# A change to a kernel

A Trainium2 kernel in raw Bass. Each change is traced through the code before it is run; then its result is given, and at the end why.

## The inputs

From the reference program:

~~~python
kernel_name = 'mk_xattn_ffn_d1_seqx_r8_3459d7'
~~~

The reference program's inputs, by name, type and shape:

~~~text
x: float32 [4, 256, 256]
ctx_512: float32 [4, 64, 64]
L0_xattn_Wq: float32 [2048, 256]
L0_xattn_w_kc_q: float32 [16, 128, 192]
L0_xattn_w_kc_kv: float32 [16, 128, 64]
L0_xattn_W_qr: float32 [16, 192, 64]
L0_xattn_W_kr: float32 [16, 64, 64]
L0_xattn_Wo: float32 [256, 2048]
L0_ffn_router_weight: float32 [64, 256]
L0_ffn_e_bias: float32 [64]
L0_ffn_w_gate: float32 [64, 256, 88]
L0_ffn_w_up: float32 [64, 256, 88]
L0_ffn_w_down: float32 [64, 88, 256]
L0_ffn_sh_gate: float32 [256, 88]
L0_ffn_sh_up: float32 [256, 88]
L0_ffn_sh_down: float32 [88, 256]
~~~

## The kernel

This version passes the check below. Parts that the changes do not touch are left out, as marked.

~~~python
import concourse.bass as bass
from concourse import mybir
from contextlib import ExitStack
P = 128
BATCH, SEQ, DIM = 4, 256, 256
TOK = BATCH * SEQ
TILES = TOK // P
TPB = SEQ // P
KEYS, DC = 64, 64
HEADS, HK, DQ, RK = 16, 128, 192, 64
PAIRS = HEADS // 2
QC = 2
QP = DQ // QC
CH = DIM // P
EXP, GRP, EPG = 64, 8, 8
TOPG, TOPK, FF = 4, 8, 88
CAP = 128
SCALE = 2.5
EPS = 1e-5
OUTS = 4
NSUM = 3
BIG = 3.0e38
PICKED = 2048.0
FAR = CAP - PICKED
NOROW = 2.0 * EXP * CAP
ROW = DIM + EXP + 4
C_NUM = DIM + EXP
C_IDENT = 0
C_KEY = C_IDENT + P
C_TOK = C_KEY + EXP
C_COS = C_TOK + TILES
C_SIN = C_COS + DC
C_TRI = C_SIN + DC
C_ALL = C_TRI + P
def program(nc, a, out, dbg):
    f32, f16, u32 = mybir.dt.float32, mybir.dt.float16, mybir.dt.uint32
    ALU, ACT, AX = mybir.AluOpType, mybir.ActivationFunctionType, mybir.AxisListType
    ctx = ExitStack()
    with ctx:
        def sb(name, shape, dt=f32):
            return ctx.enter_context(nc.sbuf_tensor(name, shape, dt))
        def sem(name):
            return ctx.enter_context(nc.semaphore(name))
        xe_table = nc.dram_tensor("xe_table", (EXP * CAP, ROW), f32, kind="Internal").ap()
        sums = [nc.dram_tensor(f"sums{s}", (TOK + CAP, DIM), f32, kind="Internal").ap() for s in range(NSUM)]
# ... lines 46 to 49 left out
        bd = sb("bd", [P, BATCH, 2, KEYS])
        g_sb = sb("g_sb", [P, CH, BATCH, PAIRS, P])
        v_sb = sb("v_sb", [P, BATCH, PAIRS, DIM])
        region = sb("region", [P, 26624])
# ... lines 54 to 56 left out
        def view(base, off, *dims):
            n = 1
            for d in dims:
                n *= d
            ap = base[:, off:off + n]
            if len(dims) == 2:
                ap = ap.rearrange("p (a b) -> p a b", b=dims[1])
            if len(dims) == 3:
                ap = ap.rearrange("p (a b c) -> p a b c", b=dims[1], c=dims[2])
            if len(dims) == 4:
                ap = ap.rearrange("p (a b c d) -> p a b c d", b=dims[1], c=dims[2], d=dims[3])
            return ap
# ... lines 69 to 76 left out
        c_sb = view(region, 20480, PAIRS, DIM)
        f_sb = view(region, 22528, PAIRS, DIM)
# ... lines 79 to 83 left out
        WG = EPG * CH * 2 * FF
        WD = EPG * DIM
        WSLOTS = 4
# ... lines 87 to 94 left out
        XS = 3
# ... lines 96 to 100 left out
        YS = 4
# ... lines 102 to 104 left out
        at = [0]
        def take(*dims):
            n = 1
            for d in dims:
                n *= d
            v = view(small, at[0], *dims)
            at[0] += n
            return v
        rmax, rsum = take(2, HEADS), take(2, HEADS)
        stats, mv = take(TILES, 6), take(TILES, 2)
        veps, lnv, rs0, rs1, rstd = take(TILES), take(TILES), take(TILES), take(TILES), take(TILES)
        ebias = take(EXP)
        el, sc = take(EXP), take(EXP)
        s0 = take(EXP + 1)
        pair = take(GRP, EPG * (EPG - 1) // 2)
        gsum = take(2 * GRP)
        top4 = take(2 * 8)
        msk = take(EXP)
        rep = take(EXP + 1)
        top8, key8 = take(8), take(TOPK)
        wsum = take(TILES)
        key, keys = take(EXP), take(EXP)
        shw = view(region, 25536, 2 * CH, FF)
        shd = view(region, 24064, DIM)
        rw = view(region, 25216, CH, EXP)
        pick16 = region[:, 24320:24576].bitcast(f16).rearrange("p (t e) -> p t e", e=EXP)
        assert at[0] <= 2048
        rows8 = sb("rows8", [P, TILES * TOPK], u32)
        ident = const[:, C_IDENT:C_IDENT + P]
        bank = [ctx.enter_context(nc.psum_tensor(f"bank{i}", [P, 512], f32)) for i in range(8)]
        names = ("ld_const ld_x ld_ctx ld_wqr0 ld_wqr1 ld_wkr ld_wkcq0 ld_wkcq1 ld_wq ld_wkv ld_wo ld_router ld_sh ld_empty "
                 "filled zeroed ctx_roped bd_zero zero_ok num_ok prep_mm prep_act prep_dve stats1 rstd1 hn1 "
                 "scores nmax expd probs pt pt_sb attn x_ok stats2 rstd2 hn2 "
                 "hn2T hn2T_sb logits elog pick slot_read rows weights spread "
                 "sh_gu sh_act sh_h sh_dn sh_added "
                 "tx xt_ok gu silu h th ht_ok dn y_ok "
                 "added outd d_chain a_chain small_ok").split()
        S = {n: sem(n) for n in names}
        s_w = [sem(f"ld_expert{s}") for s in range(WSLOTS)]
        s_xe = [[sem(f"ld_rows{s}_{hf}") for hf in range(2)] for s in range(XS)]
        s_sum = [sem(f"summed{s}") for s in range(NSUM)]
        s_acc = [[sem(f"ld_sums{s}_{q}") for q in range(OUTS)] for s in range(NSUM)]
        def sums_after(m, s):
            return 16 * ((m - s + NSUM - 1) // NSUM)
        block = ctx.enter_context(nc.Block())
        TPV = 2 * PAIRS
        items = ([("K", 0)] + [("A", n) for n in range(2)] + [("E", n) for n in range(2)]
                 + [("C", n) for n in range(4)] + [("G", n) for n in range(8)]
                 + [("H", n) for n in range(4)] + [("G", n) for n in range(8, 16)]
                 + [("F", n) for n in range(4)] + [("V", n) for n in range(TPV)])
        NI = len(items)
        NV = NI - TPV
        bank_of = [n % 8 if n < NV else 4 + (n - NV) % 4 for n in range(NI)]
        by_act = [n < 9 and it[0] != "C" or n % 2 == 0 for n, it in enumerate(items[:NV])]
        by_act += [j % 3 == 0 for j in range(TPV)]
        def out_by(n):
            a = sum(by_act[:n + 1])
            return a, n + 1 - a
        def last_of(kind):
            return max(n for n, it in enumerate(items) if it[0] == kind)
        def move_out(eng, kind, j, n, copy, done):
            b = bank[bank_of[n]]
            if kind == "K":
                eng.wait_ge(S["bd_zero"], 1)
                src = b[:, 0:256].rearrange("p (b k) -> p b k", b=BATCH)
                copy(bd[0:DC, :, 0, :], src[0:DC])
                copy(bd[DC:P, :, 1, :], src[DC:P]).then_inc(done, 1)
            if kind == "A":
                copy(a_sb[:, 4 * j:4 * j + 4, :], b[:, :].rearrange("p (a k) -> p a k", a=4)).then_inc(done, 1)
            if kind == "E":
                copy(e_sb.rearrange("p (a b) d -> p a b d", b=2)[:, :, j, :],
                     b[:, :].rearrange("p (a d) -> p a d", a=PAIRS)).then_inc(done, 1)
            if kind == "C":
                copy(c_sb[:, 2 * j:2 * j + 2, :], b[:, :].rearrange("p (a m) -> p a m", a=2)).then_inc(done, 1)
            if kind == "F":
                copy(f_sb[:, 2 * j:2 * j + 2, :], b[:, :].rearrange("p (a m) -> p a m", a=2)).then_inc(done, 1)
            if kind == "H":
                copy(hnT[:, :, 2 * j * P:(2 * j + 2) * P],
                     b[:, :].rearrange("p (c m) -> p c m", c=CH)).then_inc(done, 1)
            if kind == "G":
                copy(g_sb[:, j % 2, :, j // 2, :], b[:, :].rearrange("p (b k) -> p b k", b=BATCH)).then_inc(done, 1)
            if kind == "V":
                copy(v_sb[:, 2 * (j % 2):2 * (j % 2) + 2, j // 2, :],
                     b[:, :].rearrange("p (b m) -> p b m", b=2)).then_inc(done, 1)
        @block.sync
        def _(sp):
            sp.dma_start(ctx_sb[:, :, :], a["ctx"]).then_inc(S["ld_ctx"], 16)
            sp.dma_start(const[:, :], a["const"]).then_inc(S["ld_const"], 16)
            for j in range(2):
                hs = slice(8 * j, 8 * j + 8)
                sp.dma_start(wqr[0:QP, hs, :, :], a["wqr"][:, hs, :, :]).then_inc(S[f"ld_wqr{j}"], 16)
                sp.dma_start(wkcq[0:QP, hs, :, :], a["wkcq"][:, hs, :, :]).then_inc(S[f"ld_wkcq{j}"], 16)
            sp.dma_start(wkr[:, :, :], a["wkr"]).then_inc(S["ld_wkr"], 16)
# ... lines 198 to 206 left out
            for i in range(EPG):
                sp.dma_start(xe_table[i * GRP * CAP:(i + 1) * GRP * CAP, :].rearrange("(s g) m -> s g m", g=GRP),
                             empty.unsqueeze(1).to_broadcast([P, GRP, ROW])).then_inc(S["filled"], 16)
            sp.wait_ge(S["zero_ok"], 1)
            for s in range(NSUM):
                sp.dma_start(sums[s].rearrange("(t p) m -> p t m", p=P),
                             zeros.unsqueeze(1).to_broadcast([P, TILES + 1, DIM])).then_inc(S["zeroed"], 16)
            def load_weights(n):
                i, pr = n // 4, n % 4
                s, gs = i % WSLOTS, slice(2 * pr, 2 * pr + 2)
                sp.dma_start(wgu_sb[s][:, gs], a["wgu"][i, :, gs]).then_inc(s_w[s], 16)
                sp.dma_start(wdn_sb[s][0:FF, gs], a["wdn"][i, :, gs]).then_inc(s_w[s], 16)
            def load_rows(i, hf):
                src = xe_table[i * GRP * CAP:(i + 1) * GRP * CAP, :].rearrange("(s g) m -> s g m", g=GRP)
                sp.dma_start(xe[i % XS][:, 4 * hf:4 * hf + 4, :],
                             src[:, 4 * hf:4 * hf + 4, :]).then_inc(s_xe[i % XS][hf], 16)
            sp.wait_ge(S["prep_mm"], NI)
            sp.dma_start(shd[0:FF, :], a["shd"]).then_inc(S["ld_sh"], 16)
            for n in range(3 * 4):
                load_weights(n)
            sp.wait_ge(S["attn"], TILES)
            for n in range(3 * 4, 4 * 4):
                load_weights(n)
            sp.wait_ge(S["spread"], 16 * TILES * TOPK)
            for i in range(XS):
                for hf in range(2):
                    load_rows(i, hf)
            LAG = 3
            for n in range(EXP // 2):
                if n + 4 * WSLOTS < EXP // 2:
                    sp.wait_ge(S["dn"], n + 1)
                    load_weights(n + 4 * WSLOTS)
                m = n - LAG
                if m >= 0 and m % 2 and m // 4 + XS < GRP:
                    for s in range(NSUM):
                        sp.wait_ge(s_sum[s], sums_after(2 * m + 2, s))
# ... lines 243 to 245 left out
            for q in range(OUTS):
                ts = slice(q * TILES // OUTS, (q + 1) * TILES // OUTS)
                for s in range(NSUM):
                    sp.dma_start(acc[s][:, ts, :],
                                 sums[s][0:TOK, :].rearrange("(t p) m -> p t m", p=P)[:, ts, :]).then_inc(s_acc[s][q], 16)
            for q in range(OUTS):
                ts = slice(q * TILES // OUTS, (q + 1) * TILES // OUTS)
                sp.wait_ge(S["added"], NSUM * (q + 1))
                sp.dma_start(out.rearrange("(t p) m -> p t m", p=P)[:, ts, :], x[:, ts, :]).then_inc(S["outd"], 16)
            sp.wait_ge(S["outd"], 16 * OUTS)
        @block.tensor
        def _(pe):
            mm, tr = nc.tensor.matmul, nc.tensor.transpose
            def settle(n):
                act, dve = out_by(n)
                pe.wait_ge(S["prep_act"], act)
                if dve:
                    pe.wait_ge(S["prep_dve"], dve)
            def scores(t):
                if t >= 2:
                    pe.wait_ge(S["expd"], t - 1)
                for half in range(2):
                    for c in range(CH):
                        last = mm(bank[2 * (t % 2) + half][:, :], hnT[:, c, t * P:(t + 1) * P],
                                  g_sb[:, c, t // TPB, 4 * half:4 * half + 4, :].rearrange("p a b -> p (a b)"),
                                  start=(c == 0), stop=(c == CH - 1))
                last.then_inc(S["scores"], 1)
            pe.wait_ge(S["ld_const"], 16)
            seen = set()
            for n, (kind, j) in enumerate(items):
                b = bank[bank_of[n]]
                if n == NV:
                    settle(NV - 1)
                    scores(0)
                if n == NV + 4:
                    scores(1)
                if n >= 8:
                    settle(n - 8 if n < NV + 4 else n - 4)
                first = kind not in seen
                seen.add(kind)
                if kind == "K":
                    pe.wait_ge(S["ctx_roped"], 1)
                    for c in range(2):
                        last = tr(b[:, c * P:(c + 1) * P], kvr[:, c, :], ident)
                if kind == "A":
                    pe.wait_ge(S[f"ld_wqr{j}"], 16)
                    pe.wait_ge(S[f"ld_wkcq{j}"], 16)
                    for q in range(4):
                        for c in range(QC):
                            for h2 in range(2):
                                h = 8 * j + 2 * q + h2
                                last = mm(b[h2 * RK:(h2 + 1) * RK, q * HK:(q + 1) * HK], wqr[0:QP, h, c, :],
                                          wkcq[0:QP, h, c, :], start=(c == 0), stop=(c == QC - 1))
                if kind == "E":
                    if first:
                        pe.wait_ge(S["ld_wkr"], 16)
# ... lines 302 to 305 left out
                if kind == "C":
                    if first:
                        pe.wait_ge(S["ld_wq"], 16)
                        settle(last_of("E"))
                    for q in range(2):
                        for h2 in range(2):
                            h = 4 * j + 2 * q + h2
                            last = mm(b[h2 * DC:(h2 + 1) * DC, q * DIM:(q + 1) * DIM], e_sb[:, h, :], wq[:, h, :],
                                      start=True, stop=True)
                if kind == "F":
                    if first:
                        pe.wait_ge(S["ld_wkv"], 16)
                        pe.wait_ge(S["ld_wo"], 16)
                    for q in range(2):
                        for h2 in range(2):
                            h = 4 * j + 2 * q + h2
                            last = mm(b[h2 * DC:(h2 + 1) * DC, q * DIM:(q + 1) * DIM], wkv[:, h, :], wo[:, h, :],
                                      start=True, stop=True)
                if kind == "H":
                    pe.wait_ge(S["hn1"], 2 * j + 2)
                    for q in range(2):
                        for c in range(CH):
                            o = (c * 2 + q) * P
                            last = tr(b[:, o:o + P], hn[:, 2 * j + q, c * P:(c + 1) * P], ident)
                if kind == "G":
                    if first:
                        settle(last_of("C"))
                    p, c = j // 2, j % 2
                    last = mm(b[:, :], c_sb[:, p, c * P:(c + 1) * P],
                              bd[:, :, :, :].rearrange("p b h k -> p (b h k)"), start=True, stop=True)
                if kind == "V":
                    p, bp = j // 2, j % 2
                    for q in range(2):
                        last = mm(b[:, q * DIM:(q + 1) * DIM],
                                  bd[:, 2 * bp + q, :, :].rearrange("p h k -> p (h k)"),
                                  f_sb[:, p, :], start=True, stop=True)
                last.then_inc(S["prep_mm"], 1)
            settle(NI - 1)
            def turn_probs(t):
                pe.wait_ge(S["probs"], t + 1)
                if t:
                    pe.wait_ge(S["pt_sb"], 2 * t)
                for half in range(2):
                    for q in range(4):
                        p = 4 * half + q
                        last = tr(bank[4 + half][:, q * P:(q + 1) * P], p_sb[:, t % 2, p * P:(p + 1) * P], ident)
                    last.then_inc(S["pt"], 1)
            def attend(t, half):
                if half == 0 and t:
                    pe.wait_ge(S["x_ok"], t)
                if half == 0 and t >= 3:
                    pe.wait_ge(S["slot_read"], t - 2)
                pe.wait_ge(S["pt_sb"], 2 * t + 1 + half)
                for p in range(4 * half, 4 * half + 4):
                    last = mm(bank[6][:, 0:DIM], pt_sb[:, t % 2, p, :], v_sb[:, t // TPB, p, :],
                              start=(p == 0), stop=(p == PAIRS - 1))
                return last
            turned, routed = [0], [0]
            def bank7_read():
                if turned[0]:
                    pe.wait_ge(S["hn2T_sb"], turned[0])
                if routed[0]:
                    pe.wait_ge(S["elog"], routed[0])
            def turn_hn2(t):
                pe.wait_ge(S["hn2"], t + 1)
                bank7_read()
                for c in range(CH):
                    last = tr(bank[7][:, c * P:(c + 1) * P], hn[:, t, c * P:(c + 1) * P], ident)
                last.then_inc(S["hn2T"], 1)
                turned[0] = t + 1
            def route_logits(t):
                bank7_read()
                if t == 0:
                    pe.wait_ge(S["ld_router"], 32)
                for c in range(CH):
                    last = mm(bank[7][:, 256:256 + EXP], hnT[:, c, t * P:(t + 1) * P], rw[:, c, :],
                              start=(c == 0), stop=(c == CH - 1))
                last.then_inc(S["logits"], 1)
                routed[0] = t + 1
            def slot_numbers(t):
                pe.wait_ge(S["pick"], t + 1)
                if t >= TILES - 2:
                    pe.wait_ge(S["slot_read"], t)
                    pe.wait_ge(S["x_ok"], TILES)
                o = bank[6][:, 256:256 + EXP]
                last = mm(o, near16[:, :], pick16[:, t, :], start=True, stop=(t == 0))
                for q in range(t):
                    last = mm(o, ones16[:, :], pick16[:, q, :], start=False, stop=(q == t - 1))
                return last
            def shared_gate_up(half):
                if half == 0:
                    pe.wait_ge(S["ld_sh"], 32)
                    pe.wait_ge(S["expd"], TILES)
                pe.wait_ge(S["hn2T_sb"], 4 * half + 4)
                for gu in range(2):
                    for c in range(CH):
                        last = mm(bank[2 * half + gu][0:FF, :], shw[:, gu * CH + c, :],
                                  hnT[:, c, half * 512:(half + 1) * 512], start=(c == 0), stop=(c == CH - 1))
                last.then_inc(S["sh_gu"], 1)
            for t in range(TILES + 2):
                if t < TILES:
                    turn_probs(t)
                if t + 2 < TILES:
                    scores(t + 2)
                if t < TILES:
                    last = attend(t, 0)
                if t >= TILES:
                    shared_gate_up(t - TILES)
                if 1 <= t <= TILES:
                    turn_hn2(t - 1)
                if t < TILES:
                    last = attend(t, 1)
                if t == TILES:
                    route_logits(t - 1)
# ... lines 420 to 424 left out
            for t in range(TILES):
                if t % 4 == 0:
                    pe.wait_ge(S["sh_h"], t // 4 + 1)
                if t == 0:
                    pe.wait_ge(S["pt_sb"], 2 * TILES)
                b = bank[(4, 5, 2, 3)[t // 2]]
                last = mm(b[:, (t % 2) * DIM:(t % 2 + 1) * DIM], h_sh[0:FF, t * P:(t + 1) * P], shd[0:FF, :],
                          start=True, stop=True)
                if t % 2:
                    last.then_inc(S["sh_dn"], 1)
            def turn_rows(n):
                i, pr = n // 4, n % 4
                if pr % 2 == 0:
                    pe.wait_ge(s_xe[i % XS][pr // 2], 16 * (i // XS + 1))
                if n >= 2:
                    pe.wait_ge(S["xt_ok"], n - 1)
                for q in range(2):
                    for c in range(CH):
                        last = tr(bank[n % 2][:, (q * CH + c) * P:(q * CH + c + 1) * P],
                                  xe[i % XS][:, 2 * pr + q, c * P:(c + 1) * P], ident)
                last.then_inc(S["tx"], 1)
            def gate_up(n):
                i, pr = n // 4, n % 4
                if pr == 0:
                    pe.wait_ge(s_w[i % WSLOTS], 16 * EPG * (i // WSLOTS + 1))
                pe.wait_ge(S["xt_ok"], n + 1)
                if n >= 2:
                    pe.wait_ge(S["h"], n - 1)
                for q in range(2):
                    for c in range(CH):
                        last = mm(bank[2 + n % 2][:, q * 2 * FF:(q + 1) * 2 * FF], xt[n % 2][:, q, c, :],
                                  wgu_sb[i % WSLOTS][:, 2 * pr + q, c, :], start=(c == 0), stop=(c == CH - 1))
                last.then_inc(S["gu"], 1)
            def turn_hidden(n):
                pe.wait_ge(S["h"], n + 1)
                if n >= 2:
                    pe.wait_ge(S["ht_ok"], n - 1)
                for q in range(2):
                    last = tr(bank[4 + n % 2][0:FF, q * CAP:(q + 1) * CAP], hw[n % 2][:, q, :], ident)
                last.then_inc(S["th"], 1)
            def down(n):
                i, pr = n // 4, n % 4
                pe.wait_ge(S["ht_ok"], n + 1)
                if n >= 2:
                    pe.wait_ge(S["y_ok"], n - 1)
                for q in range(2):
                    last = mm(bank[6 + n % 2][:, q * DIM:(q + 1) * DIM], ht[n % 2][0:FF, q, :],
                              wdn_sb[i % WSLOTS][0:FF, 2 * pr + q, :], start=True, stop=True)
                last.then_inc(S["dn"], 1)
            pe.wait_ge(S["sh_added"], TILES // 2)
            pe.wait_ge(S["slot_read"], TILES)
            NP = EXP // 2
# ... lines 477 to 486 left out
        def _(act):
            A = nc.scalar.activation
            nc.scalar.preload_act_table_set("natural_log_exp_and_others")
            def copy_out(o, i):
                return A(o, i, ACT.Copy)
            def rsqrt_seed(ts, ready, n, done):
                act.wait_ge(ready, n)
                A(lnv[:, ts], veps[:, ts], ACT.Ln, scale=-2.0).then_inc(S["a_chain"], 1)
                act.wait_ge(S["a_chain"], n)
                A(rs0[:, ts], lnv[:, ts], ACT.Exp, scale=-0.5).then_inc(done, 1)
            def exp_scores(t, h0=0, h1=HEADS):
                if h0 == 0:
                    act.wait_ge(S["nmax"], t + 1)
                    if t >= 2:
                        act.wait_ge(S["pt"], 2 * (t - 1))
                for h in range(h0, h1):
                    last = A(p_sb[:, t % 2, h * KEYS:(h + 1) * KEYS],
                             bank[2 * (t % 2) + h // 8][:, h % 8 * KEYS:(h % 8 + 1) * KEYS], ACT.Exp,
                             bias=rmax[:, t % 2, h:h + 1], accum_out=rsum[:, t % 2, h:h + 1])
                if h1 == HEADS:
                    last.then_inc(S["expd"], 1)
            for n, (kind, j) in enumerate(items):
                if n == 3:
                    rsqrt_seed(slice(0, TILES), S["stats1"], 1, S["rstd1"])
                if by_act[n]:
                    act.wait_ge(S["prep_mm"], n + 1)
                    move_out(act, kind, j, n, copy_out, S["prep_act"])
                if NV + 3 <= n < NV + TPV and by_act[n]:
                    q = (n - NV) // 3 - 1
                    exp_scores(0, 4 * q, 4 * q + 4) if q < 4 else None
            exp_scores(1)
            for t in range(TILES + 1):
                if t < TILES:
                    for half in range(2):
                        act.wait_ge(S["pt"], 2 * t + half + 1)
                        if t >= 2:
                            act.wait_ge(S["attn"], t - 1)
                        A(pt_sb[:, t % 2, 4 * half:4 * half + 4, :],
                          bank[4 + half][:, :].rearrange("p (a b) -> p a b", b=P), ACT.Copy).then_inc(S["pt_sb"], 1)
                if t >= 1:
                    act.wait_ge(S["stats2"], t)
                    A(lnv[:, t - 1:t], veps[:, t - 1:t], ACT.Ln, scale=-2.0).then_inc(S["a_chain"], 1)
                    act.wait_ge(S["a_chain"], t + 1)
                    A(rs0[:, t - 1:t], lnv[:, t - 1:t], ACT.Exp, scale=-0.5).then_inc(S["rstd2"], 1)
                if t + 2 < TILES:
                    exp_scores(t + 2, 0, 8)
                if t >= 1:
                    act.wait_ge(S["hn2T"], t)
                    act.wait_ge(S["scores"], t)
                    A(hnT[:, :, (t - 1) * P:t * P], bank[7][:, 0:DIM].rearrange("p (c q) -> p c q", c=CH),
                      ACT.Copy).then_inc(S["hn2T_sb"], 1)
                if t + 2 < TILES:
                    exp_scores(t + 2, 8, 12)
                if t >= 1:
                    act.wait_ge(S["logits"], t)
                    if t >= 2:
                        act.wait_ge(S["pick"], t - 1)
                    A(el, bank[7][:, 256:256 + EXP], ACT.Exp, scale=-1.0).then_inc(S["elog"], 1)
                if t + 2 < TILES:
                    exp_scores(t + 2, 12, 16)
            for half in range(2):
                act.wait_ge(S["sh_gu"], half + 1)
                if half:
                    act.wait_ge(S["sh_h"], half)
                A(sg_sh[0:FF, :], bank[2 * half][0:FF, :], ACT.Silu).then_inc(S["sh_act"], 1)
            def rows_out(n):
                act.wait_ge(S["tx"], n + 1)
                if n >= 2:
                    act.wait_ge(S["gu"], n - 1)
                A(xt[n % 2], bank[n % 2][:, :].rearrange("p (q c s) -> p q c s", q=2, c=CH),
                  ACT.Copy).then_inc(S["xt_ok"], 1)
            def hidden_out(n):
                act.wait_ge(S["th"], n + 1)
                if n >= 2:
                    act.wait_ge(S["dn"], n - 1)
                A(ht[n % 2][0:FF], bank[4 + n % 2][0:FF, 0:2 * CAP].rearrange("p (q s) -> p q s", q=2),
                  ACT.Copy).then_inc(S["ht_ok"], 1)
            def silu(n):
                act.wait_ge(S["gu"], n + 1)
                if n >= 2:
                    act.wait_ge(S["h"], n - 1)
                A(sg[n % 2], bank[2 + n % 2][:, 0:4 * FF].rearrange("p (q u f) -> p q u f", q=2, u=2)[:, :, 0, :],
                  ACT.Silu).then_inc(S["silu"], 1)
            NP = EXP // 2
# ... lines 571 to 578 left out
        def _(dve):
            V = nc.vector
            n_chain = [0]
            def then(ins):
                n_chain[0] += 1
                ins.then_inc(S["d_chain"], 1)
                dve.wait_ge(S["d_chain"], n_chain[0])
            def mark(ins):
                n_chain[0] += 1
                ins.then_inc(S["d_chain"], 1)
                return n_chain[0]
            def after(value):
                dve.wait_ge(S["d_chain"], value)
            V.memset(bd[:, :, :, :], 0.0).then_inc(S["bd_zero"], 1)
            V.memset(zeros, 0.0).then_inc(S["zero_ok"], 1)
            V.memset(ones16[:, :], 1.0)
            V.memset(hn[:, :, C_NUM:ROW], 0.0)
# ... lines 596 to 598 left out
            then(V.memset(gsum, BIG))
            dve.wait_ge(S["ld_ctx"], 16)
            dve.wait_ge(S["ld_const"], 16)
            V.tensor_copy(near16[:, :], const[:, C_TRI:C_TRI + P])
            V.tensor_copy(hn[:, :, C_NUM].bitcast(u32), const[:, C_TOK:C_TOK + TILES])
            cosv, sinv = const[:, C_COS:C_COS + DC], const[:, C_SIN:C_SIN + DC]
            hd = DC // 2
            for c in range(2):
# ... lines 607 to 610 left out
                last = V.tensor_copy(kvr[:, c, DC:2 * DC], kvr[:, c, 0:DC])
            last.then_inc(S["ctx_roped"], 1)
            def ln_stats(t):
                then(V.bn_stats(stats[:, t, :], x[:, t, :]))
                return V.bn_aggr(mv[:, t, :], stats[:, t, :])
            def refine(ts):
                then(V.tensor_tensor(rs1[:, ts], rs0[:, ts], veps[:, ts], ALU.mult))
                then(V.tensor_tensor(rs1[:, ts], rs1[:, ts], rs0[:, ts], ALU.mult))
                then(V.scalar_tensor_tensor(rstd[:, ts], rs1[:, ts], 1.5, rs0[:, ts], ALU.add, ALU.mult))
            dve.wait_ge(S["ld_x"], 16)
            for t in range(TILES):
                last = ln_stats(t)
            then(last)
            V.tensor_scalar(veps, mv[:, :, 1], EPS, -0.5, ALU.add, ALU.mult).then_inc(S["stats1"], 1)
            dve.wait_ge(S["rstd1"], 1)
            refine(slice(0, TILES))
            for t in range(TILES):
                V.tensor_scalar(hn[:, t, 0:DIM], x[:, t, :], mv[:, t, 0:1], rstd[:, t:t + 1],
                                ALU.subtract, ALU.mult).then_inc(S["hn1"], 1)
            def softmax_max(t, half):
                if half == 0:
                    dve.wait_ge(S["scores"], t + 1)
                    if t >= 2:
                        dve.wait_ge(S["expd"], t - 1)
                last = V.tensor_reduce(rmax[:, t % 2, 8 * half:8 * half + 8],
                                       bank[2 * (t % 2) + half][:, :].rearrange("p (h k) -> p h k", h=8),
                                       AX.X, ALU.max, negate=True)
                if half == 1:
                    last.then_inc(S["nmax"], 1)
            for n, (kind, j) in enumerate(items):
                if not by_act[n]:
                    dve.wait_ge(S["prep_mm"], n + 1)
                    move_out(dve, kind, j, n, V.tensor_copy, S["prep_dve"])
                if n == NV:
                    softmax_max(0, 0)
                    softmax_max(0, 1)
                if n == NV + 4:
                    softmax_max(1, 0)
                    softmax_max(1, 1)
            heads = p_sb.rearrange("p b (h k) -> p b h k", h=HEADS)
            dve.wait_ge(S["expd"], 1)
            then(V.reciprocal(rsum[:, 0, :], rsum[:, 0, :]))
            V.tensor_tensor(heads[:, 0], heads[:, 0], rsum[:, 0, :].unsqueeze(2).to_broadcast([P, HEADS, KEYS]),
                            ALU.mult).then_inc(S["probs"], 1)
            for t in range(TILES + 3):
                at1 = t - 1 if 1 <= t <= TILES else None
                pk = t - 2 if 2 <= t < TILES + 2 else None
                pl = t - 3 if t >= 3 else None
                nm = t + 1 if t + 1 < TILES else None
                mx = t + 2 if t + 2 < TILES else None
                if t:
                    dve.wait_ge(S["attn"], t)
                if pl is not None:
                    num = bank[6][:, 256:256 + EXP]
                    q = mark(V.scalar_tensor_tensor(key, num, -float(GRP), const[:, C_KEY:C_KEY + EXP],
                                                    ALU.mult, ALU.add))
                if at1 is not None:
                    V.tensor_tensor(x[:, at1, :], x[:, at1, :], bank[6][:, 0:DIM], ALU.add).then_inc(S["x_ok"], 1)
                if pl is not None:
                    after(q)
                    V.scalar_tensor_tensor(keys, num, FAR, key, ALU.is_lt, ALU.mult).then_inc(S["slot_read"], 1)
                if pk is not None:
                    dve.wait_ge(S["elog"], pk + 1)
                    p = mark(V.tensor_scalar_add(s0[:, 0:EXP], el, 1.0))
                if at1 is not None:
                    dve.wait_ge(S["x_ok"], at1 + 1)
                    a1 = mark(V.bn_stats(stats[:, at1, :], x[:, at1, :]))
                if pk is not None:
                    after(p)
                    p = mark(V.reciprocal(s0[:, 0:EXP], s0[:, 0:EXP]))
                if pl is not None:
                    dve.wait_ge(S["slot_read"], pl + 1)
                    q = mark(V.max(key8, keys))
                if at1 is not None:
# ... lines 685 to 705 left out
                if nm is not None:
                    dve.wait_ge(S["expd"], nm + 1)
                    n = mark(V.reciprocal(rsum[:, nm % 2, :], rsum[:, nm % 2, :]))
                if pk is not None:
# ... lines 710 to 732 left out
                if at1 is not None:
                    dve.wait_ge(S["rstd2"], at1 + 1)
                    ts = slice(at1, at1 + 1)
                    a1 = mark(V.scalar_tensor_tensor(rs1[:, ts], rs0[:, ts], veps[:, ts], rs0[:, ts],
# ... lines 737 to 750 left out
                if pk is not None:
                    after(p)
                    V.tensor_single_scalar(pick16[:, pk, :], rep[:, 0:EXP], -BIG, ALU.is_equal).then_inc(S["pick"], 1)
                    then(V.scalar_tensor_tensor(s0, rep, -BIG, s0, ALU.is_equal, ALU.mult,
                                                accum_out=wsum[:, pk:pk + 1]))
# ... lines 756 to 758 left out
            for half in range(2):
                dve.wait_ge(S["sh_act"], half + 1)
                V.tensor_tensor(h_sh[0:FF, half * 512:(half + 1) * 512], sg_sh[0:FF, :], bank[2 * half + 1][0:FF, :],
                                ALU.mult).then_inc(S["sh_h"], 1)
            for j in range(TILES // 2):
                dve.wait_ge(S["sh_dn"], j + 1)
                b = bank[(4, 5, 2, 3)[j]]
                V.tensor_tensor(x[:, 2 * j:2 * j + 2, :], x[:, 2 * j:2 * j + 2, :],
                                b[:, :].rearrange("p (t m) -> p t m", t=2), ALU.add).then_inc(S["sh_added"], 1)
            def hidden(n):
                i, pr = n // 4, n % 4
                dve.wait_ge(S["silu"], n + 1)
                if n >= 2:
                    dve.wait_ge(S["th"], n - 1)
                for q in range(2):
                    g = 2 * pr + q
                    last = V.scalar_tensor_tensor(
                        hw[n % 2][:, q, :], sg[n % 2][:, q, :],
                        xe[i % XS][:, g, DIM + GRP * g + i:DIM + GRP * g + i + 1],
                        bank[2 + n % 2][:, (2 * q + 1) * FF:(2 * q + 2) * FF], ALU.mult, ALU.mult)
                last.then_inc(S["h"], 1)
            def y_out(n):
                dve.wait_ge(S["dn"], n + 1)
                for s in range(NSUM):
                    if sums_after(2 * (n - YS + 1), s) > 0:
                        dve.wait_ge(s_sum[s], sums_after(2 * (n - YS + 1), s))
                V.tensor_copy(ysb[n % YS], bank[6 + n % 2][:, :].rearrange("p (q m) -> p q m", q=2)
                              ).then_inc(S["y_ok"], 1)
            NP = EXP // 2
# ... lines 788 to 792 left out
            for q in range(OUTS):
                ts = slice(q * TILES // OUTS, (q + 1) * TILES // OUTS)
                for s in range(NSUM):
                    dve.wait_ge(s_acc[s][q], 16)
                    if s:
                        dve.wait_ge(S["added"], NSUM * q + s)
                    V.tensor_tensor(x[:, ts, :], x[:, ts, :], acc[s][:, ts, :], ALU.add).then_inc(S["added"], 1)
        @block.gpsimd
        def _(pool):
            G = nc.gpsimd
            pool.wait_ge(S["filled"], 16 * EPG)
            for t in range(TILES):
                pool.wait_ge(S["rows"], t + 1)
                pool.wait_ge(S["weights"], t + 1)
                for m in range(t * TOPK, (t + 1) * TOPK):
                    G.indirect_dma_start(
                        out=xe_table[:, :], out_offset=bass.IndirectOffsetOnAxis(ap=rows8[:, m:m + 1], axis=0),
                        in_=hn[:, t, :], in_offset=None,
                        bounds_check=EXP * CAP - 1, oob_is_err=False).then_inc(S["spread"], 16)
            pool.wait_ge(S["zeroed"], 16 * NSUM)
            for n in range(EXP // 2):
                i, pr = n // 4, n % 4
                pool.wait_ge(S["y_ok"], n + 1)
                for q in range(2):
                    m = 2 * n + q
                    s = m % NSUM
                    if m >= NSUM:
                        pool.wait_ge(s_sum[s], 16 * (m // NSUM))
                    G.indirect_dma_start(
                        out=sums[s][:, :],
                        out_offset=bass.IndirectOffsetOnAxis(
                            ap=xe[i % XS][:, 2 * pr + q, C_NUM:C_NUM + 1].bitcast(u32), axis=0),
                        in_=ysb[n % YS][:, q, :], in_offset=None, compute_op=ALU.add).then_inc(s_sum[s], 16)
def constants():
# ... lines 827 to 836 left out
    c[:, C_COS:C_COS + DC] = np.tile(cos, (P // KEYS, 1))
    c[:, C_SIN:C_SIN + DC] = np.tile(sin, (P // KEYS, 1))
    c[:, C_TRI:C_TRI + P] = np.triu(np.ones((P, P)), 1) - PICKED * np.eye(P)
    return c
def empty_row():
    import numpy as np
    r = np.zeros((P, ROW), np.float32)
    r[:, C_NUM] = (TOK + np.arange(P)).astype(np.uint32).view(np.float32)
    return r
def kernel(**inputs):
# ... lines 847 to 850 left out
    def pack(w):
        e, r, c = w.shape
        return w.reshape(GRP, EPG, r // P, P, c).transpose(1, 3, 0, 2, 4)
    gate, up = pack(v["ffn_w_gate"]), pack(v["ffn_w_up"])
    d = {
# ... lines 856 to 866 left out
        "ebias": np.tile(v["ffn_e_bias"].reshape(1, EXP), (P, 1)),
# ... lines 868 to 874 left out
    for name, arr in d.items():
        arr = np.ascontiguousarray(arr)
        arrays[f"in_{name}"] = arr
        aps[name] = nc.dram_tensor(f"in_{name}", arr.shape, mybir.dt.float32, kind="ExternalInput").ap()
    out = nc.dram_tensor("out", (TOK, DIM), mybir.dt.float32, kind="ExternalOutput").ap()
# ... lines 880 to 883 left out
~~~

## The check

Each version is built for the chip and then run in the instruction-level simulator with its race detector on. The run must end, and the outputs must be finite and agree with the reference within bounds. A version can fail by a data race, a semaphore race, a deadlock, NaN or inf, wrong values, a read of memory that it has not written, or a refusal by the build. The simulator fills memory that was never written with NaN and refuses most reads of bytes that still belong to an earlier tile. The race detector takes semaphore waits and drains, with what follows from them, as order. Queue order serves between TensorE's matmuls and transposes, except in the row-tile case below; on another engine it does not order a compute instruction's write after an earlier compute instruction's read, whatever the distance. It also counts as data races, when nothing orders them, two engines on one PSUM bank and 32-partition quadrant, reads included; two matmuls from different row tiles of one tiling mode into one bank and quadrant; and two Pool instructions in which different Q7 cores both read or both write the same 16 partitions, the cores being counted from each operand's start partition. A wait on an engine's compute instruction covers its earlier compute instructions. Most reads of SBUF or PSUM bytes last written under another tensor's name are refused, padding included.

## Change 1, to the kernel above

~~~diff
--- before.py
+++ after.py
@@ -127,13 +127,13 @@
         shw = view(region, 25536, 2 * CH, FF)
         shd = view(region, 24064, DIM)
         rw = view(region, 25216, CH, EXP)
-        pick16 = region[:, 24320:24576].bitcast(f16).rearrange("p (t e) -> p t e", e=EXP)
+        pick16 = take(TILES * EXP // 2).bitcast(f16).rearrange("p (t e) -> p t e", e=EXP)
         assert at[0] <= 2048
         rows8 = sb("rows8", [P, TILES * TOPK], u32)
         ident = const[:, C_IDENT:C_IDENT + P]
         bank = [ctx.enter_context(nc.psum_tensor(f"bank{i}", [P, 512], f32)) for i in range(8)]
         names = ("ld_const ld_x ld_ctx ld_wqr0 ld_wqr1 ld_wkr ld_wkcq0 ld_wkcq1 ld_wq ld_wkv ld_wo ld_router ld_sh ld_empty "
-                 "filled zeroed ctx_roped bd_zero zero_ok num_ok prep_mm prep_act prep_dve stats1 rstd1 hn1 "
+                 "filled zeroed late_mm late_act ctx_roped bd_zero zero_ok num_ok prep_mm prep_act prep_dve stats1 rstd1 hn1 "
                  "scores nmax expd probs pt pt_sb attn x_ok stats2 rstd2 hn2 "
                  "hn2T hn2T_sb logits elog pick slot_read rows weights spread "
                  "sh_gu sh_act sh_h sh_dn sh_added "
@@ -147,23 +147,22 @@
         def sums_after(m, s):
             return 16 * ((m - s + NSUM - 1) // NSUM)
         block = ctx.enter_context(nc.Block())
-        TPV = 2 * PAIRS
         items = ([("K", 0)] + [("A", n) for n in range(2)] + [("E", n) for n in range(2)]
-                 + [("C", n) for n in range(4)] + [("G", n) for n in range(8)]
-                 + [("H", n) for n in range(4)] + [("G", n) for n in range(8, 16)]
-                 + [("F", n) for n in range(4)] + [("V", n) for n in range(TPV)])
+                 + [("C", n) for n in range(4)] + [("G", n) for n in range(PAIRS)]
+                 + [("H", n) for n in range(4)] + [("F", n) for n in range(4)] + [("V", n) for n in range(PAIRS)])
+        late = [("G", n) for n in range(PAIRS)] + [("V", n) for n in range(PAIRS)]
+        LATE_AT = {-9: (0, 1), 0: (2, 3, 4), 1: (5, 6, 7), 2: (8, 9, 10), 3: (11, 12, 13), 4: (14, 15)}
         NI = len(items)
-        NV = NI - TPV
+        NV = NI - 4 - PAIRS
         bank_of = [n % 8 if n < NV else 4 + (n - NV) % 4 for n in range(NI)]
         by_act = [n < 9 and it[0] != "C" or n % 2 == 0 for n, it in enumerate(items[:NV])]
-        by_act += [j % 3 == 0 for j in range(TPV)]
+        by_act += [j % 3 == 0 for j in range(4 + PAIRS)]
         def out_by(n):
             a = sum(by_act[:n + 1])
             return a, n + 1 - a
         def last_of(kind):
             return max(n for n, it in enumerate(items) if it[0] == kind)
-        def move_out(eng, kind, j, n, copy, done):
-            b = bank[bank_of[n]]
+        def move_out(eng, kind, j, b, copy, done, b0=0):
             if kind == "K":
                 eng.wait_ge(S["bd_zero"], 1)
                 src = b[:, 0:256].rearrange("p (b k) -> p b k", b=BATCH)
@@ -182,10 +181,9 @@
                 copy(hnT[:, :, 2 * j * P:(2 * j + 2) * P],
                      b[:, :].rearrange("p (c m) -> p c m", c=CH)).then_inc(done, 1)
             if kind == "G":
-                copy(g_sb[:, j % 2, :, j // 2, :], b[:, :].rearrange("p (b k) -> p b k", b=BATCH)).then_inc(done, 1)
+                copy(g_sb[:, :, b0:b0 + 2, j, :], b[:, :].rearrange("p (c b k) -> p c b k", c=CH, b=2)).then_inc(done, 1)
             if kind == "V":
-                copy(v_sb[:, 2 * (j % 2):2 * (j % 2) + 2, j // 2, :],
-                     b[:, :].rearrange("p (b m) -> p b m", b=2)).then_inc(done, 1)
+                copy(v_sb[:, b0:b0 + 2, j, :], b[:, :].rearrange("p (b m) -> p b m", b=2)).then_inc(done, 1)
         @block.sync
         def _(sp):
             sp.dma_start(ctx_sb[:, :, :], a["ctx"]).then_inc(S["ld_ctx"], 16)
@@ -221,11 +219,14 @@
                 sp.dma_start(xe[i % XS][:, 4 * hf:4 * hf + 4, :],
                              src[:, 4 * hf:4 * hf + 4, :]).then_inc(s_xe[i % XS][hf], 16)
             sp.wait_ge(S["prep_mm"], NI)
+            for n in (*range(0, 4), *range(8, 12)):
+                load_weights(n)
+            sp.wait_ge(S["late_mm"], len(late))
             sp.dma_start(shd[0:FF, :], a["shd"]).then_inc(S["ld_sh"], 16)
-            for n in range(3 * 4):
+            for n in range(4, 8):
                 load_weights(n)
             sp.wait_ge(S["attn"], TILES)
-            for n in range(3 * 4, 4 * 4):
+            for n in range(12, 16):
                 load_weights(n)
             sp.wait_ge(S["spread"], 16 * TILES * TOPK)
             for i in range(XS):
@@ -261,10 +262,41 @@
                 pe.wait_ge(S["prep_act"], act)
                 if dve:
                     pe.wait_ge(S["prep_dve"], dve)
+            def fold(kind, j, b, b0):
+                for q in range(2):
+                    o = b[:, q * DIM:(q + 1) * DIM]
+                    if kind == "G":
+                        last = mm(o, c_sb[:, j, q * P:(q + 1) * P],
+                                  bd[:, b0:b0 + 2, :, :].rearrange("p b h k -> p (b h k)"), start=True, stop=True)
+                    else:
+                        last = mm(o, bd[:, b0 + q, :, :].rearrange("p h k -> p (h k)"), f_sb[:, j, :],
+                                  start=True, stop=True)
+                return last
+            turned, routed, folded = [0], [0], [0]
+            def bank7_read():
+                if turned[0]:
+                    pe.wait_ge(S["hn2T_sb"], turned[0])
+                if routed[0]:
+                    pe.wait_ge(S["elog"], routed[0])
+                if folded[0]:
+                    pe.wait_ge(S["late_act"], folded[0])
+            def fold_late(t, place):
+                if t not in LATE_AT or place >= len(LATE_AT[t]):
+                    return
+                n = LATE_AT[t][place]
+                b = bank[6 if n == 0 else 7]
+                if n > 1:
+                    bank7_read()
+                kind, j = late[n]
+                fold(kind, j, b, 2).then_inc(S["late_mm"], 1)
+                folded[0] = n + 1
             def scores(t):
                 if t >= 2:
                     pe.wait_ge(S["expd"], t - 1)
+                if t == 2 * TPB:
+                    pe.wait_ge(S["late_act"], PAIRS)
                 for half in range(2):
+                    fold_late(t - 2, half)
                     for c in range(CH):
                         last = mm(bank[2 * (t % 2) + half][:, :], hnT[:, c, t * P:(t + 1) * P],
                                   g_sb[:, c, t // TPB, 4 * half:4 * half + 4, :].rearrange("p a b -> p (a b)"),
@@ -277,7 +309,7 @@
                 if n == NV:
                     settle(NV - 1)
                     scores(0)
-                if n == NV + 4:
+                if n == NV + 6:
                     scores(1)
                 if n >= 8:
                     settle(n - 8 if n < NV + 4 else n - 4)
@@ -327,20 +359,14 @@
                         for c in range(CH):
                             o = (c * 2 + q) * P
                             last = tr(b[:, o:o + P], hn[:, 2 * j + q, c * P:(c + 1) * P], ident)
-                if kind == "G":
+                if kind in "GV":
                     if first:
-                        settle(last_of("C"))
-                    p, c = j // 2, j % 2
-                    last = mm(b[:, :], c_sb[:, p, c * P:(c + 1) * P],
-                              bd[:, :, :, :].rearrange("p b h k -> p (b h k)"), start=True, stop=True)
-                if kind == "V":
-                    p, bp = j // 2, j % 2
-                    for q in range(2):
-                        last = mm(b[:, q * DIM:(q + 1) * DIM],
-                                  bd[:, 2 * bp + q, :, :].rearrange("p h k -> p (h k)"),
-                                  f_sb[:, p, :], start=True, stop=True)
+                        settle(last_of("C" if kind == "G" else "F"))
+                    last = fold(kind, j, b, 0)
                 last.then_inc(S["prep_mm"], 1)
             settle(NI - 1)
+            fold_late(-9, 0)
+            fold_late(-9, 1)
             def turn_probs(t):
                 pe.wait_ge(S["probs"], t + 1)
                 if t:
@@ -355,17 +381,15 @@
                     pe.wait_ge(S["x_ok"], t)
                 if half == 0 and t >= 3:
                     pe.wait_ge(S["slot_read"], t - 2)
+                if half == 0 and t == 0:
+                    pe.wait_ge(S["late_act"], 1)
+                if t == 2 * TPB:
+                    pe.wait_ge(S["late_act"], 2 * PAIRS)
                 pe.wait_ge(S["pt_sb"], 2 * t + 1 + half)
                 for p in range(4 * half, 4 * half + 4):
                     last = mm(bank[6][:, 0:DIM], pt_sb[:, t % 2, p, :], v_sb[:, t // TPB, p, :],
                               start=(p == 0), stop=(p == PAIRS - 1))
                 return last
-            turned, routed = [0], [0]
-            def bank7_read():
-                if turned[0]:
-                    pe.wait_ge(S["hn2T_sb"], turned[0])
-                if routed[0]:
-                    pe.wait_ge(S["elog"], routed[0])
             def turn_hn2(t):
                 pe.wait_ge(S["hn2"], t + 1)
                 bank7_read()
@@ -407,6 +431,7 @@
                     turn_probs(t)
                 if t + 2 < TILES:
                     scores(t + 2)
+                fold_late(t, 2)
                 if t < TILES:
                     last = attend(t, 0)
                 if t >= TILES:
@@ -510,10 +535,15 @@
                     rsqrt_seed(slice(0, TILES), S["stats1"], 1, S["rstd1"])
                 if by_act[n]:
                     act.wait_ge(S["prep_mm"], n + 1)
-                    move_out(act, kind, j, n, copy_out, S["prep_act"])
-                if NV + 3 <= n < NV + TPV and by_act[n]:
-                    q = (n - NV) // 3 - 1
-                    exp_scores(0, 4 * q, 4 * q + 4) if q < 4 else None
+                    move_out(act, kind, j, bank[bank_of[n]], copy_out, S["prep_act"])
+                if n >= NV and by_act[n]:
+                    q = (n - NV) // 3
+                    exp_scores(0, 4 * q, 4 * q + 4)
+            def late_out(t, places):
+                for n in LATE_AT.get(t, ())[places]:
+                    act.wait_ge(S["late_mm"], n + 1)
+                    move_out(act, *late[n], bank[6 if n == 0 else 7], copy_out, S["late_act"], 2)
+            late_out(-9, slice(0, 2))
             exp_scores(1)
             for t in range(TILES + 1):
                 if t < TILES:
@@ -523,11 +553,13 @@
                             act.wait_ge(S["attn"], t - 1)
                         A(pt_sb[:, t % 2, 4 * half:4 * half + 4, :],
                           bank[4 + half][:, :].rearrange("p (a b) -> p a b", b=P), ACT.Copy).then_inc(S["pt_sb"], 1)
+                late_out(t, slice(0, 1))
                 if t >= 1:
                     act.wait_ge(S["stats2"], t)
                     A(lnv[:, t - 1:t], veps[:, t - 1:t], ACT.Ln, scale=-2.0).then_inc(S["a_chain"], 1)
                     act.wait_ge(S["a_chain"], t + 1)
                     A(rs0[:, t - 1:t], lnv[:, t - 1:t], ACT.Exp, scale=-0.5).then_inc(S["rstd2"], 1)
+                late_out(t, slice(1, 3))
                 if t + 2 < TILES:
                     exp_scores(t + 2, 0, 8)
                 if t >= 1:
@@ -640,11 +672,11 @@
             for n, (kind, j) in enumerate(items):
                 if not by_act[n]:
                     dve.wait_ge(S["prep_mm"], n + 1)
-                    move_out(dve, kind, j, n, V.tensor_copy, S["prep_dve"])
+                    move_out(dve, kind, j, bank[bank_of[n]], V.tensor_copy, S["prep_dve"])
                 if n == NV:
                     softmax_max(0, 0)
                     softmax_max(0, 1)
-                if n == NV + 4:
+                if n == NV + 6:
                     softmax_max(1, 0)
                     softmax_max(1, 1)
             heads = p_sb.rearrange("p b (h k) -> p b h k", h=HEADS)
~~~

### Trace

**Step 1, hunks in order.**
- `pick16` moves from `region[:, 24320:24576]` to `take(256)` in `small`.
- Two semaphores are new: `late_mm` and `late_act`.
- `items` keeps 8 G and 8 V items, and 16 more go to `late` with `LATE_AT`. NV, `by_act` and the `move_out` signature change.
- The G and V copies write `g_sb[:, :, b0:b0+2, j, :]` and `v_sb[:, b0:b0+2, j, :]`.
- SP loads weights 0-3 and 8-11 after `prep_mm`. `shd` and weights 4-7 come after `late_mm`, and 12-15 after `attn`.
- PE gains `fold` and `fold_late` (bank 6 for n=0, else bank 7), with waits in `scores` and `attend`. `scores(1)` moves to NV+6.
- ACT gains `late_out`, and the heads of `exp_scores(0)` are spread anew.
- DVE does `softmax_max(1)` at NV+6.

**Step 2, `small`.** The takes sum as follows: 64 (rmax, rsum), 64 (stats, mv), 40, 64, 128, 65, 224, 16, 16, 64, 65, 16, 8, 128. That is 962, and adding 256 gives 1218, under `assert at[0] <= 2048`. 256 fp32 words bitcast to 512 f16 are [8, 64]. DVE writes `pick16[:, pk, :]` with `pick`, and `slot_numbers(t)` waits `pick` t+1 and reads tiles 0..t only. No byte is read unwritten. The old place lay inside `f_sb` (22528 to 24576), which now lives longer, so the move is needed.

**Step 3, item numbering.** K is 0, A 1-2, E 3-4, C 5-8, G 9-16, H 17-20, F 21-24, V 25-32. NI=33, NV=33-12=21. ACT takes 21, 24, 27 and 30 of the last twelve. Items 21 to 24 use banks 4 to 7, last used by items up to 20. `settle(NV - 1)` at n=21 covers those. From n=25, `settle(n - 4)` matches the rotation over four banks. V reads all of `f_sb[:, j, :]`, and `settle(last_of("F"))` = settle(24) precedes the first V. The first G settles C.

**Step 4, first scores and the prep loops.** Could ACT and PE block each other? `scores(0)` is issued before item 21 into banks 0 and 1. DVE at n=21 does both maxima, and ACT after moving 21 waits `nmax` 1. Its heads go 0-4, 4-8, 8-12, 12-16 at n=21, 24, 27, 30, so `expd` comes once. PE issues `scores(1)` before item 27, into banks 2 and 3 (items 18 and 19, settled). DVE reaches n=27 after moving 26, and PE issued 26 before it. No cycle appears. `fold_late(-2, ...)` and `fold_late(-1, ...)` return, as those keys are absent.

**Step 5, fold shapes.** G: each q writes 256 columns, with `c_sb[:, j, q*P:...]` stationary and `bd[:, b0:b0+2]` as 2*2*64=256 moving. The bank reads as (c b k) = 2*2*128, and the destination is [P, 2, 2, 128]: three free dims, legal for both copy engines. V: q picks batch b0+q, 256 columns from `f_sb`. Together b0=0 and b0=2 cover all four batches for all eight pairs. Each matmul has start=True on its own columns, with no open group in that bank.

**Step 6, folds 0 and 1.** After `settle(NI - 1)` banks 4 to 7 are read out. Fold 0 goes to bank 6 and fold 1 to bank 7, with no wait needed. ACT copies both before `exp_scores(1)`. `attend(0, 0)` waits `late_act` 1 before bank 6 is rewritten. `turn_probs(0)` uses banks 4 and 5 only.

**Step 7, iteration 0.** PE: `turn_probs(0)`, then `scores(2)` with fold 2 (waits `late_act` 2) and fold 3 (waits 3), then fold 4 (waits 4). ACT: both `pt_sb` copies, then outs 2, 3, 4, then `exp_scores(2)`. Fold 3 needs out 2, which ACT reaches after `pt` 2, already issued. `nmax` 3 follows `scores(2)`, which ends without needing out 3. It runs through.

**Step 8, iterations 1 and 2.** Fold 5 waits `late_act` 5. Fold 6, inside `scores(3)`, waits 6, given by `late_out(1, slice(0, 1))`, which stands before `act.wait_ge(S["stats2"], t)`. So `scores(3)` never depends on DVE's `stats2`, wherever the maxima lie in the hidden DVE lines. Fold 7 waits 7, after `rstd2`, and DVE's iteration 1 needs only `attn` 1, `expd` 3, `rstd2` 1 and at most `scores` 4. At t=2 fold 8 also waits `elog` 1, if the hidden lines route tile 0 by then; ACT gives that in its iteration 1. `scores(4)` waits `late_act` 8, met after out 7.

**Step 9, iterations 3 and 4, where `elog` meets `pick`.** Fold 11 waits at most `elog` 2. ACT's second `elog` waits `pick` 1, from DVE iteration 2, which needs at most `scores` 5, `expd` 4 and `rstd2` 2. All come from PE and ACT iterations up to 2. Fold 14 likewise needs `elog` 3, `pick` 2, DVE iteration 3, at most `scores` 6. Fold 15 needs out 14, before ACT's `stats2` wait. `attend(4, 0)` waits `late_act` 16: out 15 follows `stats2` 4, from DVE iteration 4, which needs `attn` 4 (issued at t=3) and at most `scores` 7, already issued. No cycle closes.

**Step 10, bank 7.** Its writers include folds from n=2, `turn_hn2` and `route_logits`. All three call `bank7_read`, which waits on `hn2T_sb`, `elog` and `late_act` to the newest use. The Trainium skill's PSUM page makes any two engines on one bank and quadrant at once an error, reads included. Here only ACT reads bank 7, and each next PE write waits for that read. `route_logits` accumulates c=0,1 in adjacent instructions, so no fold's start flag cuts in. In bank 6 only fold 0 is added, before any `attend` group opens.

**Step 11, `g_sb` and `v_sb`.** Late copies write batches 2 and 3, while `scores` of tiles 0-3 and `attend` of 0-3 read batches 0 and 1. Tile 4 waits `late_act` 8 and 16 in turn. Later tiles inherit that order on PE.

**Step 12, SP and overlays.** `late_mm` 16 means all reads of `c_sb` and `f_sb` are done, and `shd` (24064-24320, inside `f_sb`) loads after it. Slots 0 and 2 load earlier. Their offsets are in left-out lines, so whether they miss 20480-24576 cannot be shown; the same holds for `p_sb` and `pt_sb`. Each slot still gets 4*2*16=128 on its own semaphore. SP's wait blocks nothing the folds need, provided the router load sits in the earlier hidden lines, as `rw` is loaded nowhere later in print.

**Step 13, semaphores.** `late_mm` is raised only by PE, `late_act` only by ACT, in order, and never cleared. Distinct increments cannot meet one wait.

**Step 14, weighing.** No printed line yields a fault. The riskiest new access is the late folds' reads of `c_sb` and `f_sb` beside early weight loads. It is closed in print by `sp.wait_ge(S["late_mm"], len(late))` for `shd` and slot 1, and left to unseen offsets for slots 0 and 2. The forecast is a pass; the fallback would be a data race on those overlays.

Verdict before the run: it passes the check (chance of passing: 82 in 100).

### Result

The version passed the check.

## Why change 1 passed

A near version failed with a data race:

~~~text
PsumBankConflict: PSUM bank conflict (core 0): Activation READ(bank6) and the earlier PE WRITE(bank6) both use PSUM bank 6, partitions 0-31, and nothing orders them: the earlier instruction is PE instruction #140 and engine Activation is only synchronized with PE instructions through #138.
Prior Instruction I-441 :  PE Matmult out=[dt.float32@bank6_set+256:[[512, 128], [1, 256]]] in=[dt.float32@region_set+24064:[[26624, 128], [1, 256]], dt.float32@bd_set+128:[[512, 128], [1, 128]]] start_tensor_calc=True stop_tensor_calc=True tile_size=(128, 128) tile_position=(0, 0)  update:S[prep_mm]++1
[cut]
~~~

From that version to this one:

~~~diff
--- before.py
+++ after.py
@@ -152,5 +152,5 @@
                  + [("H", n) for n in range(4)] + [("F", n) for n in range(4)] + [("V", n) for n in range(PAIRS)])
         late = [("G", n) for n in range(PAIRS)] + [("V", n) for n in range(PAIRS)]
-        LATE_AT = {-1: (0, 1), 0: (2, 3, 4), 1: (5, 6, 7), 2: (8, 9, 10), 3: (11, 12, 13), 4: (14, 15)}
+        LATE_AT = {-9: (0, 1), 0: (2, 3, 4), 1: (5, 6, 7), 2: (8, 9, 10), 3: (11, 12, 13), 4: (14, 15)}
         NI = len(items)
         NV = NI - 4 - PAIRS
@@ -366,6 +366,6 @@
                 last.then_inc(S["prep_mm"], 1)
             settle(NI - 1)
-            fold_late(-1, 0)
-            fold_late(-1, 1)
+            fold_late(-9, 0)
+            fold_late(-9, 1)
             def turn_probs(t):
                 pe.wait_ge(S["probs"], t + 1)
@@ -544,5 +544,5 @@
                     act.wait_ge(S["late_mm"], n + 1)
                     move_out(act, *late[n], bank[6 if n == 0 else 7], copy_out, S["late_act"], 2)
-            late_out(-1, slice(0, 2))
+            late_out(-9, slice(0, 2))
             exp_scores(1)
             for t in range(TILES + 1):
~~~

The easiest place to break was the clash between `LATE_AT` keys and the `t - 2` that `scores` passes to `fold_late`. The code calls `scores(0)` and `scores(1)` during prep, which gives -2 and -1. With `LATE_AT = {-9: (0, 1), 0: ...}` neither key exists, so folds 0 and 1 are issued only by the explicit calls after `settle(NI - 1)`. Each then raises `late_mm` once.

In the near version the key was -1. `scores(1)`, issued before item 27, therefore already ran folds 0 and 1 and raised `late_mm` to 2. ACT's `act.wait_ge(S["late_mm"], n + 1)` for n=0 could then pass on the early fold.

The message fits. Its write goes to bank 6 with `prep_mm`, reading `region_set+24064` (`f_sb` pair 6) and `bd_set+128` (batch 1), so it is the second matmul of V item 31. ACT had last waited for item 30. The reader is likely the late copy of fold 0, since item 31 itself is moved by DVE.

The deciding rule, that two engines may not be unordered on one bank and quadrant, comes from the message and from the skill page on PSUM, which makes it a real hazard on trn2. Chip behaviour was not run.

The trace in hindsight. Step 4 decided it, with "those keys are absent": that is the exact difference from the near version. Step 6 completes it with `settle(NI - 1)` before folds 0 and 1.

One false step: step 10, "Here only ACT reads bank 7". Prep items 28 and 32 also use bank 7 and DVE moves them out; `settle(NI - 1)` closes those reads before fold 1.

Step 14 ranked the weight overlays as riskiest, though the near version broke at the key. Step 12 rested on left-out offsets for slots 0 and 2, and steps 8 and 9 on left-out routing and DVE lines; the pass settles these for the simulator only.

To carry over. When a schedule table is looked up with a shifted loop index, list every index the callers pass, prologue calls included. Check that a key reserved for an explicit call cannot be hit early, which would raise its semaphore before the intended write.
